# A change to a kernel

A Trainium2 kernel in raw Bass. Each change is traced through the code before it is run; then its result is given, and at the end why.

## The inputs

From the reference program:

~~~python
kernel_name = 'mk_hybrid_d1_jaxref_r4_2da719'
~~~

The reference program's inputs, by name, type and shape:

~~~text
L0_attn_a_x: float32 [2, 2048, 256]
L0_attn_a_qkv_w: float32 [768, 256]
L0_attn_a_proj_w: float32 [256, 256]
L0_attn_a_proj_b: float32 [256]
L0_attn_a_slopes: float32 [16]
L0_attn_b_proj_w: float32 [256, 256]
L0_attn_b_proj_b: float32 [256]
L0_attn_b_wq: float32 [16, 16, 16]
L0_attn_b_wk: float32 [16, 16, 16]
L0_ffn_w_router: float32 [256]
L0_ffn_W1: float32 [256, 1024]
L0_ffn_b1: float32 [1024]
L0_ffn_W2: float32 [1024, 256]
L0_ffn_b2: float32 [256]
~~~

## The kernel

This version passes the check below. Parts that the changes do not touch are left out, as marked.

~~~python
import math
from contextlib import ExitStack, contextmanager
import numpy as np
import concourse.bass as bass
from concourse import mybir
F32 = mybir.dt.float32
BF16 = mybir.dt.bfloat16
I32 = mybir.dt.int32
U32 = mybir.dt.uint32
ALU = mybir.AluOpType
ACT = mybir.ActivationFunctionType
AX = mybir.AxisListType
P = 128
BATCH, SEQ, DM = 2, 2048, 256
TOK = BATCH * SEQ
NT = TOK // P
HEADS, HD = 16, 16
DH = DM // P
# ... lines 19 to 21 left out
CHUNK = 512
NCHUNK = TOK // CHUNK
EPS = 1e-5
Q_PARTS = (0, 0, 0, 1, 1, 2)
# ... lines 26 to 29 left out
UNIT_Q = 2048
QC = UNIT_Q // CHUNK
VW = 32
GROUP = 3
P_SLOTS = 4
# ... lines 35 to 40 left out
def transpose_steps(pe, act, src, dst, ident, psum, tiles, src_ready, copied, done):
    steps = [(quad, half) for quad in range(tiles // 4) for half in range(DH)]
    def on_pe():
        for n, (quad, half) in enumerate(steps):
# ... lines 45 to 48 left out
            for j in range(4):
                last = pe.matmul(psum[:, n % 4, P * j:P * (j + 1)],
                                 src[:, 4 * quad + j, P * half:P * (half + 1)], ident[:, :],
                                 is_transpose=True, start=True, stop=True)
            last.then_inc(done, 1)
    def on_act():
        for n, (quad, half) in enumerate(steps):
# ... lines 56 to 60 left out
def semaphores(nc, phase):
    taken = []
    def sem(name):
        taken.append(nc.alloc_semaphore(f"{phase}_{name}"))
        return taken[-1]
    yield sem
    nc.clear_and_free_semaphores(taken)
# ... lines 68 to 106 stand in the diff
        def _(pe):
            on_pe, _, _ = transpose_steps(pe, None, hs, hT, sh.ident, psum, NT, hs_ready, copied, transposed)
# ... lines 109 to 118 stand in the diff
    for part in range(3):
        dst = scratch[8 * rt:8 * rt + 8, HD * part:HD * (part + 1), SEQ * b:SEQ * (b + 1)]
        eng.dma_start(dst, buf[:, part, :]).then_inc(stored, 16)
def load_queries(eng, dst, part_of, loaded):
    for part in range(3):
        at, times = HD * Q_PARTS.index(part), Q_PARTS.count(part)
        rows = part_of(part)
        eng.dma_start(dst[at:at + HD * times, :], rows.unsqueeze(0).to_broadcast([times] + list(rows.shape))).then_inc(loaded, 16)
def load_keys(eng, dst, rows_of, loaded):
    at = 0
    for n in (3, 2, 1):
        eng.dma_start(dst[at:at + HD * n, :], rows_of(n)).then_inc(loaded, 16)
        at += HD * n
HALVES_SWAPPED = [HD * (i // HD) + (i + HD // 2) % HD for i in range(32)]
def project(nc, sh, name, hT, q_dram, k_dram, rotary):
# ... lines 134 to 138 left out
    with ExitStack() as ctx:
        sb = lambda n, s, d: ctx.enter_context(nc.sbuf_tensor(f"{name}_{n}", s, d))
        sem = ctx.enter_context(semaphores(nc, name))
# ... lines 142 to 173 left out
        block = ctx.enter_context(nc.Block())
# ... lines 175 to 209 left out
        def _(pe):
            pe.wait_ge(loaded, 32)
            if not rotary:
                for n in range(2 * NCHUNK):
# ... lines 214 to 216 left out
                    for a in range(DH):
                        last = pe.matmul(proj[:, n % 4, :], wv[:, a, P * rt:P * (rt + 1)],
# ... lines 219 to 336 left out
FAR_AT = [0, 0, 4, 12]
FAR = 24
SHIFT, NEAR_SHIFT, FAR_SHIFT = 16.0, 44.0, 40.0
LEAST, MOST, MOST_BEFORE = 1e-8, 1e30, 1e20
def attention(nc, sh, name, q_dram, k_dram, keys, scale, distance=False):
    NK = keys // P
    TILES = [(kt, qc) for kt in range(NK) for qc in range(QC)]
    SIZES = groups_of(len(TILES))
    G = len(SIZES)
# ... lines 346 to 358 left out
    with ExitStack() as ctx:
        sb = lambda n, s, d: ctx.enter_context(nc.sbuf_tensor(f"{name}_{n}", s, d))
        sem = ctx.enter_context(semaphores(nc, name))
        Q = sb("Q", [rows_q, 2, UNIT_Q], BF16)
        K = sb("K", [rows_q, 2, keys], BF16)
# ... lines 364 to 370 left out
        S = ctx.enter_context(nc.psum_tensor(f"{name}_S", [P, 2, GROUP, CHUNK], F32))
        O = ctx.enter_context(nc.psum_tensor(f"{name}_O", [P, 2, CHUNK], F32))
        loaded = [sem("loaded0"), sem("loaded1")]
        scored, exped, weighed, used = sem("scored"), sem("exped"), sem("weighed"), sem("used")
        v_ready, out_copied, turned, inverted, normed = (
# ... lines 376 to 381 stand in the diff
        FILLS = 4 if distance else 2
        def load(sp, h, u):
            cols = slice(UNIT_Q * u, UNIT_Q * (u + 1))
            k_cols = cols if keys == SEQ else slice(0, keys)
            load_queries(sp, Q[:, u, :], lambda part: q_dram[h, HD * part:HD * (part + 1), cols], loaded[u])
            load_keys(sp, K[:, u, :], lambda n: k_dram[h, 0:HD * n, k_cols], loaded[u])
            if distance:
# ... lines 389 to 391 left out
            def _(sp):
                for u in range(2):
                    load(sp, 0, u)
            if distance:
                @block.scalar
                def _(act):
                    for h in range(HEADS):
                        act.activation(near[:, h, :], sh.near_d[:], ACT.Exp, bias=sh.shift[:, 1:2],
                                       scale=sh.slope8[:, h:h + 1])
                        act.activation(far[:, h, :], sh.far_d[:], ACT.Exp, bias=sh.shift[:, 2:3],
                                       scale=sh.slope8[:, h:h + 1])
            @block.gpsimd
            def _(pool):
                pool.memset(V[:], 0.0).then_inc(filled, 1)
                pool.wait_ge(filled, 1)
                pool.memset(V[:, :, :, HD:HD + 1], 1.0).then_inc(filled, 1)
                if distance:
                    pool.memset(VF[:], 0.0).then_inc(filled, 1)
                    pool.wait_ge(filled, 3)
                    pool.memset(VF[:, :, :, HD + 1:HD + 2], 1.0).then_inc(filled, 1)
                pool.wait_ge(filled, FILLS)
                if not distance:
                    for u in range(2):
                        pool.tensor_copy(V[:, u, :, 0:HD], sh.V[:, 0:NK, 0:HD]).then_inc(v_ready, 1)
            @block.vector
            def _(dve):
                if distance:
                    dve.memset(K[ROWS:rows_q, :, :], 1.0)
                dve.memset(sh.within[:], 1.0).then_inc(guarded, 1)
                dve.memset(inv[:], 0.0).then_inc(used, P_SLOTS)
                dve.memset(sums[:], 0.0).then_inc(normed, CREDIT)
        block = ctx.enter_context(nc.Block())
        out_v = sh.attn[:, :, :].rearrange("p (u j a) (h d) -> p u a j h d", u=2, j=4, d=HD)
        @block.sync
        def _(sp):
            with sp.Fori(0, HEADS - 1) as i:
                h = sp.snap(i + 1)
                frees = [sp.snap(i * G2 + G * (u + 1)) for u in range(2)]
                for u in range(2):
                    sp.wait_ge(scored, frees[u])
                    load(sp, h, u)
        def scores(pe, i, gg, first):
# ... lines 434 to 438 left out
            for n, (kt, qc) in enumerate(tiles_of(g)):
                r = rows_q if before(kt, qc) else ROWS
                last = pe.matmul(S[:, gg % 2, n, :], K[0:r, u, P * kt:P * (kt + 1)],
                                 Q[0:r, u, CHUNK * qc:CHUNK * (qc + 1)], start=True, stop=True)
            last.then_inc(scored, 1)
        def weigh(pe, i, gg):
# ... lines 445 to 448 left out
            pe.wait_ge(exped, i * G2 + gg + 1)
# ... lines 450 to 453 left out
            for n, (kt, qc) in enumerate(tiles_of(g)):
                v = VF[:, u, FAR_AT[qc] + kt, :] if before(kt, qc) else V[:, u, kt, :]
                last = pe.matmul(O[32 * qc:32 * (qc + 1), u, :], v, probs[:, gg % P_SLOTS, n, :],
                                 start=kt == 0, stop=kt == NK - 1, skip_group_check=True)
            last.then_inc(used, 1)
        def turn(pe, i, u):
            pe.wait_ge(out_copied, i * 2 + u + 1)
            for a in range(4):
                last = pe.matmul(O[:, u, P * a:P * (a + 1)], sums[:, u, P * a:P * (a + 1)], sh.ident[:, :],
                                 is_transpose=True, start=True, stop=True, skip_group_check=True)
# ... lines 464 to 470 stand in the diff
                        scores(pe, i, ahead, False)
# ... lines 472 to 485 stand in the diff
                for gg in range(G2):
                    n = SIZES[gg % G]
                    act.wait_ge(scored, i * G2 + gg + 1)
                    act.wait_ge(used, i * G2 + gg + 1)
                    act.activation(probs[:, gg % P_SLOTS, 0:n, :], S[:, gg % 2, 0:n, :], ACT.Exp,
                                   bias=sh.shift[:, 0:1], scale=scale).then_inc(exped, 1)
        @block.vector
        def _(dve):
            def copy_out(i, u):
                dve.wait_ge(used, i * G2 + G * (u + 1) + P_SLOTS)
                dve.tensor_copy(sums[:, u, :], O[:, u, :]).then_inc(out_copied, 1)
            def normalise(i, u):
                dve.wait_ge(turned, i * 2 + u + 1)
                turned_sums = O[:, u, :].rearrange("p (a j w) -> p a j w", a=4, j=4)
                dve.reciprocal(inv[:, u, :, :].rearrange("p a j -> p a j"), turned_sums[:, :, :, HD]).then_inc(inverted, 1)
                dve.wait_ge(inverted, i * 2 + u + 1)
                def within(column, limit, op):
                    dve.scalar_tensor_tensor(out=sh.within[:, :, :], in0=turned_sums[:, :, :, column], scalar=limit,
                                             in1=sh.within[:, :, :], op0=op, op1=ALU.mult).then_inc(guarded, 1)
# ... lines 505 to 509 left out
                if distance:
# ... lines 511 to 513 left out
                for a in range(4):
                    last = dve.tensor_tensor(out_v[:, u, a, :, i, :], turned_sums[:, a, :, 0:HD], inv_b[:, a],
                                             ALU.mult)
                last.then_inc(normed, 1)
# ... lines 518 to 524 stand in the diff
                        if diagonal(kt, qc):
                            dve.wait_ge(exped, i * G2 + gg + 1)
                            a = kt % QC
                            p = probs[:, gg % P_SLOTS, n, P * a:]
# ... lines 529 to 547 stand in the diff
                def values(i, u):
                    src = sh.V[:, NK * u:NK * (u + 1), :].rearrange("p t (h d) -> p t h d", d=HD)
                    pool.tensor_copy(V[:, u, :, 0:HD], src[:, :, i, :])
                    for qc in range(1, QC):
                        at, n = FAR_AT[qc], QC * qc
                        f = far[:, i, at:at + n].unsqueeze(2)
                        pool.tensor_tensor(VF[:, u, at:at + n, 0:HD], src[:, 0:n, i, :],
                                           f.to_broadcast([P, n, HD]), ALU.mult)
                    pool.tensor_copy(VF[:, u, :, HD:HD + 1], far[:, i, :].unsqueeze(2)).then_inc(v_ready, 1)
                for u in range(2):
                    values(0, u)
                with pool.Fori(1, HEADS) as i:
                    for u in range(2):
                        pool.wait_ge(used, (i - 1) * G2 + G * (u + 1) + P_SLOTS)
                        values(i, u)
def guard(nc, sh, name, distance):
    with ExitStack() as ctx:
        sb = lambda n, s, d: ctx.enter_context(nc.sbuf_tensor(f"{name}_{n}", s, d))
# ... lines 566 to 568 left out
        sem = ctx.enter_context(semaphores(nc, name))
        reduced, step = sem("reduced"), sem("step")
        block = ctx.enter_context(nc.Block())
        @block.vector
        def _(dve):
            dve.tensor_reduce(least[:, 0:1], sh.within[:, :, :], AX.XY, ALU.min).then_inc(step, 1)
            dve.wait_ge(step, 1)
            if distance:
                dve.tensor_reduce(least[:, 1:2], sh.slope8[:, :], AX.X, ALU.min).then_inc(step, 1)
                dve.wait_ge(step, 2)
                dve.scalar_tensor_tensor(out=outside[:], in0=least[:, 1:2], scalar=0.0, in1=least[:, 0:1],
                                         op0=ALU.is_ge, op1=ALU.mult).then_inc(step, 1)
                dve.wait_ge(step, 3)
                dve.tensor_scalar(outside[:], outside[:], -1.0, 1.0, ALU.mult, ALU.add).then_inc(step, 1)
            else:
                dve.tensor_scalar(outside[:], least[:, 0:1], -1.0, 1.0, ALU.mult, ALU.add).then_inc(step, 1)
            dve.wait_ge(reduced, 1)
            dve.tensor_copy(sh.flag[:], anywhere[0:1, :]).then_inc(step, 1)
            dve.wait_ge(step, 5 if distance else 3)
        @block.gpsimd
        def _(pool):
            pool.wait_ge(step, 4 if distance else 2)
            pool.partition_all_reduce(anywhere[:, :], outside[:, :], P, bass.bass_isa.ReduceOp.max).then_inc(reduced, 1)
def general_attention(nc, sh, name, q_dram, k_dram, keys, scale, distance):
# ... lines 593 to 595 left out
    with ExitStack() as ctx:
        sb = lambda n, s, d: ctx.enter_context(nc.sbuf_tensor(f"{name}_{n}", s, d))
        Q = sb("Q", [ROWS, P], BF16)
        K = sb("K", [ROWS, keys], BF16)
        L = sb("L", [P, keys], F32)
# ... lines 601 to 605 left out
        S = ctx.enter_context(nc.psum_tensor(f"{name}_S", [P, 4, CHUNK], F32))
        T = ctx.enter_context(nc.psum_tensor(f"{name}_T", [P, 2, CHUNK], F32))
        O = ctx.enter_context(nc.psum_tensor(f"{name}_O", [P, CHUNK], F32))
        sem = ctx.enter_context(semaphores(nc, name))
        loaded, scored, biased, taken, maxed, exped = (
            sem("loaded"), sem("scored"), sem("biased"), sem("taken"), sem("maxed"), sem("exped"))
        turned, copied, weighed, inverted, finished, table = (
            sem("turned"), sem("copied"), sem("weighed"), sem("inverted"), sem("finished"), sem("table"))
        with nc.Block() as block:
            @block.vector
            def _(dve):
                dve.memset(inv[:], 0.0).then_inc(finished, 1)
        block = ctx.enter_context(nc.Block())
        out_v = sh.attn[:, :, :].rearrange("p (u t) (h d) -> p u t h d", u=2, d=HD)
        v_v = sh.V[:, :, :].rearrange("p (u t) (h d) -> p u t h d", u=2, d=HD)
        def rounds(eng, body, before=None):
# ... lines 622 to 632 left out
        def _(sp):
            q_v = q_dram.rearrange("h r (u t n) -> h r u t n", u=2, n=P)
            k_v = k_dram.rearrange("h r (u n) -> h r u n", u=2)
            def load(h, u, qt, n):
                free = sp.snap(n + 1)
                sp.wait_ge(finished, free)
                load_queries(sp, Q, lambda part: q_v[h, HD * part:HD * (part + 1), u, qt, :], loaded)
                load_keys(sp, K, lambda m: k_v[h, 0:HD * m, u, :] if keys == SEQ else k_dram[h, 0:HD * m, :], loaded)
            rounds(sp, load)
        @block.tensor
        def _(pe):
            def round_(h, u, qt, n):
                pe.wait_ge(loaded, n * 96 + 96)
                for half in range(NHALF):
                    if half:
                        pe.wait_ge(taken, n * NHALF + half)
                    for j in range(4):
                        at = UNIT_Q * half + CHUNK * j
                        last = pe.matmul(S[:, j, :], Q[:, :], K[:, at:at + CHUNK], start=True, stop=True)
                    last.then_inc(scored, 1)
                pe.wait_ge(exped, n + 1)
                def weigh(quad):
                    pe.wait_ge(copied, n * NQUAD + quad + 1)
                    for j in range(4):
                        kt = 4 * quad + j
                        v = v_v[:, u, kt, h, :] if keys == SEQ else v_v[:, kt // QT, kt % QT, h, :]
                        last = pe.matmul(O[:, 0:HD], probsT[:, quad % 2, P * j:P * (j + 1)], v,
                                         start=kt == 0, stop=kt == keys // P - 1)
                    last.then_inc(weighed, 1)
                for quad in range(NQUAD):
                    for j in range(4):
                        at = CHUNK * quad + P * j
                        last = pe.matmul(T[:, quad % 2, P * j:P * (j + 1)], L[:, at:at + P], sh.ident[:, :],
                                         is_transpose=True, start=True, stop=True)
# ... lines 667 to 672 left out
        def _(act):
            def round_(h, u, qt, n):
                act.wait_ge(maxed, n + 1)
                act.activation(L[:, :], L[:, :], ACT.Exp, bias=neg_max[:, :], accum_out=total[:, :]).then_inc(exped, 1)
                for quad in range(NQUAD):
                    act.wait_ge(turned, n * NQUAD + quad + 1)
                    if quad >= 2:
                        act.wait_ge(weighed, n * NQUAD + quad - 1)
                    act.activation(probsT[:, quad % 2, :], T[:, quad % 2, :], ACT.Copy).then_inc(copied, 1)
            rounds(act, round_)
        @block.vector
        def _(dve):
# ... lines 685 to 710 left out
            rounds(dve, round_, (lambda: dve.wait_ge(table, 2)) if distance else None)
        if distance:
            @block.gpsimd
            def _(pool):
                flag = pool.value_load(sh.flag[0:1, 0:1], min_val=0, max_val=1)
                with pool.If(flag > 0):
                    pool.iota(ahead[:, :], pattern=[[1, 2 * SEQ]], base=-SEQ, channel_multiplier=-1,
                              allow_small_or_imprecise_dtypes=True).then_inc(table, 1)
                    pool.wait_ge(table, 1)
                    pool.tensor_scalar(ahead[:, :], ahead[:, :], 0.0, None, ALU.min).then_inc(table, 1)
                with pool.Else():
                    pass
def project_out(nc, sh):
    with ExitStack() as ctx:
        sb = lambda n, s, d: ctx.enter_context(nc.sbuf_tensor("po_" + n, s, d))
        sem = ctx.enter_context(semaphores(nc, "po_"))
        w = sb("w", [P, DH, DM], F32)
        bias = sb("bias", [P, DM], F32)
        T = sb("T", [P, DH, TOK], F32)
        psum = ctx.enter_context(nc.psum_tensor("po_ps", [P, 4, CHUNK], F32))
# ... lines 731 to 736 stand in the diff
        def _(sp):
            sp.dma_start(w[:], sh.dram["wo"].rearrange("(a p) n -> p a n", p=P)).then_inc(loaded, 16)
            sp.dma_start(bias[:], sh.dram["bo"].rearrange("(o n) -> o n", o=1).to_broadcast([P, DM])).then_inc(loaded, 16)
        @block.tensor
        def _(pe):
            on_pe, _, steps = transpose_steps(pe, None, sh.attn, T, sh.ident, psum, NT, lambda e, q: None,
                                              copied, transposed)
            on_pe()
            pe.wait_ge(loaded, 32)
            for t in range(NT):
                if t % 4 == 0:
                    pe.wait_ge(copied, 2 * (t // 4 + 1))
                if t >= 4:
                    pe.wait_ge(added, t - 3)
                for a in range(DH):
                    last = pe.matmul(acc[:, t % 4, 0:DM], T[:, a, P * t:P * (t + 1)], w[:, a, :],
                                     start=a == 0, stop=a == DH - 1)
                last.then_inc(done, 1)
        @block.scalar
        def _(act):
            _, on_act, _ = transpose_steps(None, act, sh.attn, T, sh.ident, psum, NT, None, copied, transposed)
            on_act()
        @block.gpsimd
        def _(pool):
            pool.wait_ge(loaded, 32)
            for t in range(NT):
                pool.tensor_tensor(sh.x[:, t, :], sh.x[:, t, :], bias[:], ALU.add).then_inc(biased, 1)
        @block.vector
        def _(dve):
            for t in range(NT):
# ... lines 767 to 784 stand in the diff
    HALF = BT // 2
    NF = FF // P
    BC = KEEP // CHUNK
    CT = CHUNK // P
    TURNS = DH * KT // 4
    with ExitStack() as ctx:
        sb = lambda n, s, d: ctx.enter_context(nc.sbuf_tensor(f"{name}_{n}", s, d))
        pb = lambda n, s: ctx.enter_context(nc.psum_tensor(f"{name}_{n}", s, F32))
        sem = ctx.enter_context(semaphores(nc, name))
        w_router = sb("w_router", [P, DM], F32)
        w1 = sb("w1", [P, DH, FF], F32)
# ... lines 796 to 803 stand in the diff
        hs = sb("hs", [P, NT, DM], F32)
        prod = sb("prod", [P, 2, DM], F32)
        scores = sb("scores", [P, NT], F32)
        gate = sb("gate", [P, NT], F32)
        scoresT = sb("scoresT", [BT, BATCH, P], F32)
        all_scores = sb("all_scores", [P, BATCH, SEQ], F32)
        compared = sb("compared", [P, 2, SEQ], BF16)
        tied = sb("tied", [P, 2, P], F32)
        counts = sb("counts", [P, NT, 3], F32)
        rank = sb("rank", [P, NT], F32)
        out_of = sb("out_of", [P, NT], F32)
        index = sb("index", [P, NT], U32)
        kept = sb("kept", [P, BATCH, KT, DM], F32)
        keptT = sb("keptT", [P, DH, KEEP], F32)
        hidden = sb("hidden", [P, 2, NF, CHUNK], F32)
        gathered = sb("gathered", [P, NT, DM], F32)
# ... lines 820 to 828 stand in the diff
        scattered = [sem(f"scattered{b}") for b in range(BATCH)]
        kept_loaded = [sem(f"kept_loaded{b}") for b in range(BATCH)]
        filled, drained, downed, biased = sem("filled"), sem("drained"), sem("downed"), sem("biased")
        stored = [sem(f"stored{b}") for b in range(BATCH)]
        gather_cleared = sem("gather_cleared")
        gathered_sem = [sem(f"gathered{n}") for n in range(2 * BATCH)]
# ... lines 835 to 840 stand in the diff
            sp.dma_start(w1[:], sh.dram["w1"].rearrange("(a p) n -> p a n", p=P)).then_inc(w1_loaded, 16)
            sp.dma_start(b1[:], sh.dram["b1"]).then_inc(w1_loaded, 16)
            sp.dma_start(w2[:], sh.dram["w2"].rearrange("(f p) n -> p f n", p=P)).then_inc(w2_loaded, 16)
            sp.dma_start(b2[:], sh.dram["b2"].rearrange("(o n) -> o n", o=1).to_broadcast([P, DM])).then_inc(w2_loaded, 16)
            def spread_scores(b):
                flat = sh.dram["scores"][SEQ * b:SEQ * (b + 1)]
                sp.wait_ge(scores_copied, b + 1)
                sp.dma_start(flat.rearrange("(t p) -> t p", p=P), scoresT[:, b, :]).then_inc(written[b], 16)
                sp.wait_ge(written[b], 16)
                sp.dma_start(all_scores[:, b, :], flat.rearrange("(o n) -> o n", o=1).to_broadcast([P, SEQ])).then_inc(spread[b], 16)
            def load_kept(b):
                sp.wait_ge(scattered[b], 16 * BT)
                sp.dma_start(kept[:, b, :, :], sh.dram[f"kept{b}"].rearrange("(s p) n -> p s n", p=P)).then_inc(kept_loaded[b], 16)
            def store_updates(b):
                sp.wait_ge(biased, KT * (b + 1))
                sp.dma_start(sh.dram[f"update{b}"].rearrange("(s p) n -> p s n", p=P), kept[:, b, :, :]).then_inc(stored[b], 16)
# ... lines 857 to 861 left out
            if last_layer:
                out_v = sh.dram["out"].rearrange("(t p) c -> p t c", p=P)
                for g in range(2 * BATCH):
                    tiles = slice(HALF * g, HALF * (g + 1))
                    sp.wait_ge(updated, HALF * (g + 1))
                    sp.dma_start(out_v[:, tiles, :], sh.x[:, tiles, :]).then_inc(out_done, 16)
                sp.wait_ge(out_done, 2 * BATCH * 16)
            for b in range(BATCH):
# ... lines 870 to 892 stand in the diff
                    dve.wait_ge(hs_done, t + 1)
                    if t >= 2:
                        dve.wait_ge(scored, t - 1)
                    dve.tensor_tensor_reduce(out=prod[:, t % 2, :], in0=hs[:, t, :], in1=w_router[:, :],
                                             scale=1.0, scalar=0.0, op0=ALU.mult, op1=ALU.add,
# ... lines 898 to 929 stand in the diff
                dve.tensor_tensor(sh.x[:, tiles, :], sh.x[:, tiles, :], hs[:, tiles, :], ALU.add).then_inc(summed, 1)
            def add_bias(c):
                for n in range(CT * c, CT * (c + 1)):
                    dve.wait_ge(downed, n + 1)
                    dve.tensor_tensor(kept[:, n // KT, n % KT, :], down[:, n % 4, 0:DM], b2[:], ALU.add).then_inc(biased, 1)
            def update(g):
                dve.wait_ge(gathered_sem[g], HALF * 16)
# ... lines 937 to 954 stand in the diff
            sum_batch(0)
            dve.wait_ge(spread[1], 16)
# ... lines 957 to 965 left out
            dve.wait_ge(gated, 1)
            dve.wait_ge(summed, 2)
# ... lines 968 to 982 stand in the diff
                return up[:, n % 4, :]
            def turn_kept(b):
                pe.wait_ge(kept_loaded[b], 16)
                for k in range(TURNS):
                    n = BANKS_B * b + k
                    out = bank(n)
                    a, first = k % DH, 4 * (k // DH)
                    for j in range(4):
                        last = pe.matmul(out[:, P * j:P * (j + 1)], kept[:, b, first + j, P * a:P * (a + 1)],
                                         sh.ident[:, :], is_transpose=True, start=True, stop=True)
                    last.then_inc(filled, 1)
                pe.wait_ge(drained, BANKS_B * b + TURNS)
            def up_chunk(c):
                b, at = c // BC, CHUNK * (c % BC)
                for f in range(NF):
                    out = bank(BANKS_B * b + TURNS + NF * (c % BC) + f)
                    for a in range(DH):
                        last = pe.matmul(out, w1[:, a, P * f:P * (f + 1)], keptT[:, a, at:at + CHUNK],
                                         start=a == 0, stop=a == DH - 1)
                    last.then_inc(filled, 1)
            def down_chunk(c):
                b = c // BC
                pe.wait_ge(drained, BANKS_B * b + TURNS + NF * (c % BC + 1))
                for n in range(CT * c, CT * (c + 1)):
                    if n >= 4:
                        pe.wait_ge(biased, n - 3)
                    for f in range(NF):
                        last = pe.matmul(down[:, n % 4, 0:DM], hidden[:, c % 2, f, P * (n % CT):P * (n % CT + 1)],
                                         w2[:, f, :], start=f == 0, stop=f == NF - 1)
                    last.then_inc(downed, 1)
            pe.wait_ge(w1_loaded, 32)
            pe.wait_ge(w2_loaded, 32)
            pe.wait_ge(scores_copied, BATCH)
            for b in range(BATCH):
                turn_kept(b)
                for c in range(BC * b, BC * (b + 1)):
                    up_chunk(c)
                for c in range(BC * b, BC * (b + 1)):
# ... lines 1021 to 1030 stand in the diff
                    n = BANKS_B * b + k
                    a, first = k % DH, 4 * (k // DH)
                    act.wait_ge(filled, n + 1)
                    act.activation(keptT[:, a, P * first:P * (first + 4)], up[:, n % 4, :], ACT.Copy).then_inc(drained, 1)
# ... lines 1035 to 1041 left out
                                       bias=b1[:, f:f + 1]).then_inc(drained, 1)
                if b == 0:
                    act.wait_ge(scored, NT)
# ... lines 1045 to 1050 stand in the diff
                    pool.wait_ge(indexed, g + 1)
                    for t in range(HALF * g, HALF * (g + 1)):
                        pool.indirect_dma_start(
                            out=sh.dram[f"kept{b}"], out_offset=bass.IndirectOffsetOnAxis(index[:, t:t + 1], 0),
                            in_=hs[:, t, :], in_offset=None, bounds_check=KEEP - 1,
                            oob_is_err=False).then_inc(scattered[b], 16)
            pool.wait_ge(gather_cleared, 1)
            for b in range(BATCH):
                pool.wait_ge(stored[b], 16)
                for g in range(2 * b, 2 * b + 2):
                    for t in range(HALF * g, HALF * (g + 1)):
                        pool.indirect_dma_start(
                            out=gathered[:, t, :], out_offset=None, in_=sh.dram[f"update{b}"],
                            in_offset=bass.IndirectOffsetOnAxis(index[:, t:t + 1], 0), bounds_check=KEEP - 1,
# ... lines 1065 to 1070 stand in the diff
    with ExitStack() as ctx:
        sb = lambda n, s, d: ctx.enter_context(nc.sbuf_tensor(n, s, d))
        sh.x = sb("x", [P, NT, DM], F32)
        sh.ident = sb("ident_sb", [P, P], F32)
# ... lines 1075 to 1094 stand in the diff
                    sh.near_d = actx.enter_context(nc.sbuf_tensor("near_d", [P, CHUNK], F32))
                    sh.far_d = actx.enter_context(nc.sbuf_tensor("far_d", [P, FAR], F32))
                sh.V = actx.enter_context(nc.sbuf_tensor(f"V{layer}", [P, NT, DM], F32))
                with nc.sbuf_tensor(f"hT{layer}", [P, DH, TOK], F32) as hT:
                    with nc.sbuf_tensor(f"h{layer}", [P, NT, DM], F32) as h:
                        layer_norm(nc, sh, f"ln{layer}", h, hT)
                    project_scope(nc, sh, layer, hT)
                sh.attn = actx.enter_context(nc.sbuf_tensor(f"attn{layer}", [P, NT, DM], F32))
# ... lines 1103 to 1120 left out
def lay_out(v):
# ... lines 1122 to 1144 left out
    for r, name in enumerate(("wq", "wk")):
        for h in range(HEADS):
            at = HD * (h % 8)
# ... lines 1148 to 1160 left out
    dram = {n: nc.dram_tensor("in_" + n, list(arrays[n].shape), mybir.dt.from_np(arrays[n].dtype),
                              kind="ExternalInput").ap() for n in INPUTS}
    dram["out"] = nc.dram_tensor("out_0", [TOK, DM], F32, kind="ExternalOutput").ap()
    for n, (shape, dt) in SCRATCH.items():
        dram[n] = nc.dram_tensor("scratch_" + n, shape, dt).ap()
# ... lines 1166 to 1174 left out
~~~

## The check

Each version is built for the chip and then run in the instruction-level simulator with its race detector on. The run must end, and the outputs must be finite and agree with the reference within bounds. A version can fail by a data race, a semaphore race, a deadlock, NaN or inf, wrong values, a read of memory that it has not written, or a refusal by the build. The simulator fills memory that was never written with NaN and refuses most reads of bytes that still belong to an earlier tile.

## Change 1, to the kernel above

~~~diff
--- before.py
+++ after.py
@@ -68,39 +68,32 @@
     nc.all_engine_barrier()
 class Shared:
     pass
+def statistics(dve, sh, tiles, stats_done):
+    for t in tiles:
+        dve.bn_stats(sh.stats[:, t, :], sh.x[:, t, :]).then_inc(stats_done, 1)
+    dve.wait_ge(stats_done, tiles.stop)
+    for t in tiles:
+        dve.bn_aggr(sh.mv[:, t, :], sh.stats[:, t, :])
 def layer_norm(nc, sh, name, hs, hT):
-    GT = 8
     with ExitStack() as ctx:
         sb = lambda n, s, d: ctx.enter_context(nc.sbuf_tensor(f"{name}_{n}", s, d))
         sem = ctx.enter_context(semaphores(nc, name))
-        stats = sb("stats", [P, NT, 6], F32)
-        mv = sb("mv", [P, NT, 2], F32)
         var = sb("var", [P, NT], F32)
         std = sb("std", [P, NT], F32)
         rstd = sb("rstd", [P, NT], F32)
         psum = ctx.enter_context(nc.psum_tensor(f"{name}_ps", [P, 4, CHUNK], F32))
-        stats_done, mv_done, var_done, std_done = sem("stats"), sem("mv"), sem("var"), sem("std")
+        var_done, std_done = sem("var"), sem("std")
         rstd_done, hs_done, copied, transposed = sem("rstd"), sem("hs"), sem("copied"), sem("tr")
         block = ctx.enter_context(nc.Block())
         @block.vector
         def _(dve):
-            for g in range(NT // GT):
-                span = slice(GT * g, GT * (g + 1))
-                for t in range(GT * g, GT * (g + 1)):
-                    dve.bn_stats(stats[:, t, :], sh.x[:, t, :]).then_inc(stats_done, 1)
-                dve.wait_ge(stats_done, GT * (g + 1))
-                for t in range(GT * g, GT * (g + 1)):
-                    dve.bn_aggr(mv[:, t, :], stats[:, t, :]).then_inc(mv_done, 1)
-                dve.wait_ge(mv_done, GT * (g + 1))
-                dve.tensor_scalar(var[:, span], mv[:, span, 1], EPS, None, ALU.add).then_inc(var_done, 1)
-            for g in range(NT // GT):
-                span = slice(GT * g, GT * (g + 1))
-                dve.wait_ge(std_done, g + 1)
-                dve.reciprocal(rstd[:, span], std[:, span]).then_inc(rstd_done, 1)
-                dve.wait_ge(rstd_done, g + 1)
-                for t in range(GT * g, GT * (g + 1)):
-                    dve.tensor_scalar(hs[:, t, :], sh.x[:, t, :], mv[:, t, 0:1], rstd[:, t:t + 1],
-                                      ALU.subtract, ALU.mult).then_inc(hs_done, 1)
+            dve.tensor_scalar(var[:], sh.mv[:, :, 1], EPS, None, ALU.add).then_inc(var_done, 1)
+            dve.wait_ge(std_done, 1)
+            dve.reciprocal(rstd[:], std[:]).then_inc(rstd_done, 1)
+            dve.wait_ge(rstd_done, 1)
+            for t in range(NT):
+                dve.tensor_scalar(hs[:, t, :], sh.x[:, t, :], sh.mv[:, t, 0:1], rstd[:, t:t + 1],
+                                  ALU.subtract, ALU.mult).then_inc(hs_done, 1)
         def hs_ready(pe, quad):
             pe.wait_ge(hs_done, 4 * (quad + 1))
         @block.tensor
@@ -109,10 +102,8 @@
             on_pe()
         @block.scalar
         def _(act):
-            for g in range(NT // GT):
-                span = slice(GT * g, GT * (g + 1))
-                act.wait_ge(var_done, g + 1)
-                act.activation(std[:, span], var[:, span], ACT.Sqrt).then_inc(std_done, 1)
+            act.wait_ge(var_done, 1)
+            act.activation(std[:], var[:], ACT.Sqrt).then_inc(std_done, 1)
             _, on_act, _ = transpose_steps(None, act, hs, hT, sh.ident, psum, NT, hs_ready, copied, transposed)
             on_act()
 def store_parts(eng, scratch, rt, b, buf, stored):
@@ -376,6 +367,7 @@
             sem("v_ready"), sem("out_copied"), sem("turned"), sem("inverted"), sem("normed"))
         filled, v_copied = sem("filled"), sem("v_copied")
         guarded = sem("guarded")
+        TURN_AT, COPY_AT = 6, 1
         LOADS = 16 * (7 if distance else 6)
         GUARDS = 3 if distance else 2
         CREDIT = 2
@@ -464,7 +456,7 @@
             last.then_inc(turned, 1)
         @block.tensor
         def _(pe):
-            def head(i, last):
+            def head(i, first, last):
                 for gg in range(G2):
                     ahead = gg + LEAD
                     if ahead < G2:
@@ -472,14 +464,17 @@
                     elif not last:
                         scores(pe, i + 1, ahead - G2, False)
                     weigh(pe, i, gg)
-                    if gg == G + 6:
+                    if gg == TURN_AT and not first:
+                        turn(pe, i - 1, 1)
+                    if gg == G + TURN_AT:
                         turn(pe, i, 0)
-                turn(pe, i, 1)
             for gg in range(LEAD):
                 scores(pe, 0, gg, True)
-            with pe.Fori(0, HEADS - 1) as i:
-                head(i, False)
-            head(HEADS - 1, True)
+            head(0, True, False)
+            with pe.Fori(1, HEADS - 1) as i:
+                head(i, False, False)
+            head(HEADS - 1, False, True)
+            turn(pe, HEADS - 1, 1)
         @block.scalar
         def _(act):
             with act.Fori(0, HEADS) as i:
@@ -518,7 +513,7 @@
             def next_values(i, u):
                 src = sh.V[:, :, :].rearrange("p t (h d) -> p t h d", d=HD)
                 dve.tensor_scalar(V[:, u, :, 0:HD], src[:, :, i + 1, :], 1.0, None, ALU.mult).then_inc(v_ready, 1)
-            def head(i, last):
+            def head(i, first, last):
                 for gg in range(G2):
                     u, g = gg // G, gg % G
                     for n, (kt, qc) in enumerate(tiles_of(g)):
@@ -529,19 +524,24 @@
                             dve.scalar_tensor_tensor(out=p, in0=p, scalar=math.exp(-NEAR_SHIFT),
                                                      in1=near[:, i, 0:CHUNK - P * a], op0=ALU.mult,
                                                      op1=ALU.mult).then_inc(weighed, 1)
-                    if gg == G:
+                    if gg == COPY_AT and not first:
+                        copy_out(i - 1, 1)
+                        if not distance:
+                            next_values(i - 1, 1)
+                    if gg == TURN_AT + 1 and not first:
+                        normalise(i - 1, 1)
+                    if gg == G + COPY_AT:
                         copy_out(i, 0)
                         if not distance and not last:
                             next_values(i, 0)
-                    if gg == G + 7:
+                    if gg == G + TURN_AT + 1:
                         normalise(i, 0)
-                copy_out(i, 1)
-                if not distance and not last:
-                    next_values(i, 1)
-                normalise(i, 1)
-            with dve.Fori(0, HEADS - 1) as i:
-                head(i, False)
-            head(HEADS - 1, True)
+            head(0, True, False)
+            with dve.Fori(1, HEADS - 1) as i:
+                head(i, False, False)
+            head(HEADS - 1, False, True)
+            copy_out(HEADS - 1, 1)
+            normalise(HEADS - 1, 1)
         if distance:
             @block.gpsimd
             def _(pool):
@@ -731,6 +731,7 @@
         acc = ctx.enter_context(nc.psum_tensor("po_acc", [P, 4, CHUNK], F32))
         loaded, copied, transposed, done, added, biased = (
             sem("loaded"), sem("copied"), sem("transposed"), sem("done"), sem("added"), sem("biased"))
+        stats_done = sem("stats_done")
         block = ctx.enter_context(nc.Block())
         on_pe, on_act, steps = None, None, None
         @block.sync
@@ -767,18 +768,23 @@
                 dve.wait_ge(done, t + 1)
                 dve.wait_ge(biased, t + 1)
                 dve.tensor_tensor(sh.x[:, t, :], sh.x[:, t, :], acc[:, t % 4, 0:DM], ALU.add).then_inc(added, 1)
+                if t % 4 == 3:
+                    dve.wait_ge(added, t + 1)
+                    statistics(dve, sh, range(t - 3, t + 1), stats_done)
 def add_attention(nc, sh):
     with semaphores(nc, "aa") as sem:
-        added = sem("added")
+        added, stats_done = sem("added"), sem("stats_done")
+        half = NT // 2
         with nc.Block() as block:
             @block.vector
             def _(dve):
-                half = NT // 2
                 for n in range(2):
                     tiles = slice(half * n, half * (n + 1))
                     dve.tensor_tensor(sh.x[:, tiles, :], sh.x[:, tiles, :], sh.attn[:, tiles, :],
                                       ALU.add).then_inc(added, 1)
-                dve.wait_ge(added, 2)
+                for n in range(2):
+                    dve.wait_ge(added, n + 1)
+                    statistics(dve, sh, range(half * n, half * (n + 1)), stats_done)
 def feed_forward(nc, sh, name, last_layer):
     BT = NT // BATCH
     KT = KEEP // P
@@ -796,8 +802,6 @@
         w2 = sb("w2", [P, NF, DM], F32)
         b1 = sb("b1", [P, NF], F32)
         b2 = sb("b2", [P, DM], F32)
-        stats = sb("stats", [P, NT, 6], F32)
-        mv = sb("mv", [P, NT, 2], F32)
         var = sb("var", [P, NT], F32)
         std = sb("std", [P, NT], F32)
         rstd = sb("rstd", [P, NT], F32)
@@ -820,9 +824,10 @@
         up = pb("up", [P, 4, CHUNK])
         down = pb("down", [P, 4, CHUNK])
         router_loaded, w1_loaded, w2_loaded = sem("router_loaded"), sem("w1_loaded"), sem("w2_loaded")
-        stats_done, mv_done, var_done, std_done = sem("stats_done"), sem("mv_done"), sem("var_done"), sem("std_done")
+        stats_done, var_done, std_done = sem("stats_done"), sem("var_done"), sem("std_done")
         rstd_done, hs_done, scored = sem("rstd_done"), sem("hs_done"), sem("scored")
         turned, scores_copied, counts_cleared = sem("turned"), sem("scores_copied"), sem("counts_cleared")
+        passed = sem("passed")
         written = [sem(f"written{b}") for b in range(BATCH)]
         spread = [sem(f"spread{b}") for b in range(BATCH)]
         counted, ranked, indexed = sem("counted"), sem("ranked"), sem("indexed")
@@ -835,6 +840,9 @@
         gated, summed, updated, out_done = sem("gated"), sem("summed"), sem("updated"), sem("out_done")
         block = ctx.enter_context(nc.Block())
         BANKS_B = TURNS + BC * NF
+        COUNTED = [2 * t + max(t - BT - 1, 0) for t in range(NT + 1)]
+        RANKED = [0, 3, 6, 8, 10]
+        BEHIND = DM + P
         @block.sync
         def _(sp):
             sp.dma_start(w_router[:], sh.dram["wr"].rearrange("(o n) -> o n", o=1).to_broadcast([P, DM])).then_inc(router_loaded, 16)
@@ -870,23 +878,9 @@
                 sp.wait_ge(stored[b], 16)
         @block.vector
         def _(dve):
-            def statistics(b):
-                tiles = range(BT * b, BT * (b + 1))
-                for t in tiles:
-                    dve.bn_stats(stats[:, t, :], sh.x[:, t, :]).then_inc(stats_done, 1)
-                dve.wait_ge(stats_done, BT * (b + 1))
-                for t in tiles:
-                    dve.bn_aggr(mv[:, t, :], stats[:, t, :]).then_inc(mv_done, 1)
-                dve.wait_ge(mv_done, BT * (b + 1))
-                span = slice(BT * b, BT * (b + 1))
-                dve.tensor_scalar(var[:, span], mv[:, span, 1], EPS, None, ALU.add).then_inc(var_done, 1)
             def normalise(b):
-                span = slice(BT * b, BT * (b + 1))
-                dve.wait_ge(std_done, b + 1)
-                dve.reciprocal(rstd[:, span], std[:, span]).then_inc(rstd_done, 1)
-                dve.wait_ge(rstd_done, b + 1)
                 for t in range(BT * b, BT * (b + 1)):
-                    dve.tensor_scalar(hs[:, t, :], sh.x[:, t, :], mv[:, t, 0:1], rstd[:, t:t + 1],
+                    dve.tensor_scalar(hs[:, t, :], sh.x[:, t, :], sh.mv[:, t, 0:1], rstd[:, t:t + 1],
                                       ALU.subtract, ALU.mult).then_inc(hs_done, 1)
             def score(b):
                 for t in range(BT * b, BT * (b + 1)):
@@ -898,32 +892,41 @@
                                              accum_out=scores[:, t:t + 1]).then_inc(scored, 1)
             def copy_scores(b):
                 dve.wait_ge(turned, b + 1)
-                dve.tensor_copy(scoresT[:, b, :], down[0:BT, b, 0:P]).then_inc(scores_copied, 1)
+                dve.tensor_copy(scoresT[:, b, :], down[0:BT, b, DM:DM + P]).then_inc(scores_copied, 1)
+            def higher(t, at):
+                b = t // BT
+                dve.tensor_scalar(compared[:, t % 2, at:SEQ], all_scores[:, b, at:SEQ], scores[:, t:t + 1], None,
+                                  ALU.is_gt, ALU.add, accum_out=counts[:, t, 1:2]).then_inc(counted, 1)
+            def ties(t, at):
+                dve.scalar_tensor_tensor(out=tied[:, t % 2, :], in0=all_scores[:, t // BT, at:at + P],
+                                         scalar=scores[:, t:t + 1], in1=sh.earlier[:], op0=ALU.is_equal,
+                                         op1=ALU.mult, accum_out=counts[:, t, 2:3]).then_inc(counted, 1)
             def count(t):
                 b, at = t // BT, P * (t % BT)
-                own, mine = all_scores[:, b, :], scores[:, t:t + 1]
                 if t >= 2:
-                    dve.wait_ge(counted, 3 * (t - 1))
-                if at:
-                    dve.tensor_scalar(compared[:, t % 2, 0:at], own[:, 0:at], mine, None, ALU.is_ge, ALU.add,
-                                      accum_out=counts[:, t, 0:1]).then_inc(counted, 1)
-                else:
-                    dve.memset(compared[:, t % 2, 0:1], 0.0).then_inc(counted, 1)
-                    dve.wait_ge(counted, 3 * t + 1)
-                dve.tensor_scalar(compared[:, t % 2, at:SEQ], own[:, at:SEQ], mine, None, ALU.is_gt, ALU.add,
-                                  accum_out=counts[:, t, 1:2]).then_inc(counted, 1)
-                dve.scalar_tensor_tensor(out=tied[:, t % 2, :], in0=own[:, at:at + P], scalar=mine,
-                                         in1=sh.earlier[:], op0=ALU.is_equal, op1=ALU.mult,
-                                         accum_out=counts[:, t, 2:3]).then_inc(counted, 1)
+                    dve.wait_ge(counted, COUNTED[t - 1])
+                    if b == 0:
+                        dve.wait_ge(passed, t - 1)
+                if b and at:
+                    dve.tensor_scalar(compared[:, t % 2, 0:at], all_scores[:, b, 0:at], scores[:, t:t + 1], None,
+                                      ALU.is_ge, ALU.add, accum_out=counts[:, t, 0:1]).then_inc(counted, 1)
+                higher(t, at)
+                ties(t, at)
             def rank_half(g):
                 tiles = slice(HALF * g, HALF * (g + 1))
                 for t in range(HALF * g, HALF * (g + 1)):
                     count(t)
-                dve.wait_ge(counted, 3 * HALF * (g + 1))
+                dve.wait_ge(counted, COUNTED[HALF * (g + 1)])
                 dve.tensor_reduce(rank[:, tiles], counts[:, tiles, :], AX.X, ALU.add).then_inc(ranked, 1)
-                dve.wait_ge(ranked, 2 * g + 1)
+                if g < 2:
+                    first = max(HALF * g, 1)
+                    dve.wait_ge(ranked, RANKED[g] + 1)
+                    dve.wait_ge(passed, min(HALF * (g + 1) - 1, BT - 1))
+                    dve.tensor_tensor(rank[:, first:tiles.stop], rank[:, first:tiles.stop],
+                                      down[:, 2 * g, BEHIND + first:BEHIND + tiles.stop], ALU.subtract).then_inc(ranked, 1)
+                dve.wait_ge(ranked, RANKED[g + 1] - 1)
                 dve.tensor_scalar(out_of[:, tiles], rank[:, tiles], float(KEEP), float(16 * SLOTS), ALU.is_ge, ALU.mult).then_inc(ranked, 1)
-                dve.wait_ge(ranked, 2 * g + 2)
+                dve.wait_ge(ranked, RANKED[g + 1])
                 dve.tensor_tensor(index[:, tiles], rank[:, tiles], out_of[:, tiles], ALU.add).then_inc(indexed, 1)
             def sum_batch(b):
                 tiles = slice(BT * b, BT * (b + 1))
@@ -937,18 +940,19 @@
                 for t in range(HALF * g, HALF * (g + 1)):
                     dve.scalar_tensor_tensor(out=sh.x[:, t, :], in0=gathered[:, t, :], scalar=gate[:, t:t + 1],
                                              in1=sh.x[:, t, :], op0=ALU.mult, op1=ALU.add).then_inc(updated, 1)
-            dve.memset(counts[:], 0.0).then_inc(counts_cleared, 1)
-            statistics(0)
+            dve.tensor_scalar(var[:], sh.mv[:, :, 1], EPS, None, ALU.add).then_inc(var_done, 1)
+            dve.wait_ge(std_done, 1)
+            dve.reciprocal(rstd[:], std[:]).then_inc(rstd_done, 1)
+            dve.wait_ge(rstd_done, 1)
             normalise(0)
             dve.wait_ge(router_loaded, 16)
             score(0)
             copy_scores(0)
-            statistics(1)
-            dve.wait_ge(counts_cleared, 1)
+            normalise(1)
+            dve.wait_ge(counts_cleared, 1 + BT)
             dve.wait_ge(spread[0], 16)
             rank_half(0)
             rank_half(1)
-            normalise(1)
             score(1)
             copy_scores(1)
             dve.wait_ge(hs_done, NT)
@@ -968,15 +972,30 @@
             update(0)
             update(1)
             add_bias(3)
-            update(2)
-            update(3)
+            if not last_layer:
+                dve.wait_ge(updated, BT)
+                statistics(dve, sh, range(0, BT), stats_done)
+            for g in (2, 3):
+                update(g)
+                if not last_layer:
+                    dve.wait_ge(updated, HALF * (g + 1))
+                    statistics(dve, sh, range(HALF * g, HALF * (g + 1)), stats_done)
             dve.wait_ge(updated, NT)
         @block.tensor
         def _(pe):
-            for b in range(BATCH):
+            def turn_scores(b):
                 pe.wait_ge(scored, BT * (b + 1))
-                pe.matmul(down[0:BT, b, 0:P], scores[:, BT * b:BT * (b + 1)], sh.ident[:, :], is_transpose=True,
-                          start=True, stop=True).then_inc(turned, 1)
+                pe.matmul(down[0:BT, b, DM:DM + P], scores[:, BT * b:BT * (b + 1)], sh.ident[:, :],
+                          is_transpose=True, start=True, stop=True).then_inc(turned, 1)
+            turn_scores(0)
+            for t in range(BT - 1):
+                pe.wait_ge(counted, COUNTED[t + 1] - 1)
+                for later in range(t + 1, BT):
+                    last = pe.matmul(down[:, later // HALF * 2, BEHIND + later:BEHIND + later + 1],
+                                     compared[:, t % 2, P * later:P * (later + 1)], sh.ones[:, :],
+                                     start=t == 0, stop=t == later - 1, skip_group_check=True)
+                last.then_inc(passed, 1)
+            turn_scores(1)
             def bank(n):
                 if n >= 4:
                     pe.wait_ge(drained, n - 3)
@@ -1021,10 +1040,8 @@
                     down_chunk(c)
         @block.scalar
         def _(act):
-            for b in range(BATCH):
-                span = slice(BT * b, BT * (b + 1))
-                act.wait_ge(var_done, b + 1)
-                act.activation(std[:, span], var[:, span], ACT.Sqrt).then_inc(std_done, 1)
+            act.wait_ge(var_done, 1)
+            act.activation(std[:], var[:], ACT.Sqrt).then_inc(std_done, 1)
             act.wait_ge(w1_loaded, 32)
             for b in range(BATCH):
                 for k in range(TURNS):
@@ -1045,6 +1062,10 @@
                     act.activation(gate[:], scores[:], ACT.Sigmoid).then_inc(gated, 1)
         @block.gpsimd
         def _(pool):
+            pool.memset(counts[:], 0.0).then_inc(counts_cleared, 1)
+            pool.wait_ge(counts_cleared, 1)
+            for t in range(BT):
+                pool.memset(counts[:, t, 0:1], float(P * t)).then_inc(counts_cleared, 1)
             pool.memset(gathered[:], 0.0).then_inc(gather_cleared, 1)
             for b in range(BATCH):
                 for g in range(2 * b, 2 * b + 2):
@@ -1065,6 +1086,30 @@
                             oob_is_err=False).then_inc(gathered_sem[g], 16)
 INPUTS = ["x", "wqk", "wv", "cos", "sin", "slopes", "near_d", "far_d", "back", "wo", "bo",
           "wb", "bb", "bb_col", "wqk_heads", "wr", "w1", "b1", "w2", "b2", "ident", "earlier"]
+def load_tokens(nc, sh):
+    PARTS = 4
+    with semaphores(nc, "load") as sem:
+        part_loaded = [sem(f"part_loaded{n}") for n in range(PARTS)]
+        constants_loaded, stats_done = sem("constants_loaded"), sem("stats_done")
+        tiles = [range(NT // PARTS * n, NT // PARTS * (n + 1)) for n in range(PARTS)]
+        with nc.Block() as block:
+            @block.sync
+            def _(sp):
+                x_v = sh.dram["x"].rearrange("(t p) c -> p t c", p=P)
+                for n in range(PARTS):
+                    span = slice(tiles[n].start, tiles[n].stop)
+                    sp.dma_start(sh.x[:, span, :], x_v[:, span, :]).then_inc(part_loaded[n], 16)
+                sp.dma_start(sh.ident[:], sh.dram["ident"]).then_inc(constants_loaded, 16)
+                sp.dma_start(sh.earlier[:], sh.dram["earlier"]).then_inc(constants_loaded, 16)
+                sp.wait_ge(constants_loaded, 32)
+            @block.vector
+            def _(dve):
+                for n, value in enumerate((-SHIFT, NEAR_SHIFT, FAR_SHIFT)):
+                    dve.memset(sh.shift[:, n:n + 1], value)
+                dve.memset(sh.ones[:], 1.0)
+                for n in range(PARTS):
+                    dve.wait_ge(part_loaded[n], 16)
+                    statistics(dve, sh, tiles[n], stats_done)
 def build(nc, dram, stop_after=99):
     sh = Shared()
     sh.dram = dram
@@ -1075,20 +1120,12 @@
         sh.earlier = sb("earlier_sb", [P, P], F32)
         sh.slope8 = sb("slope8", [P, HEADS], F32)
         sh.shift = sb("shift", [P, 3], F32)
+        sh.stats = sb("stats", [P, NT, 6], F32)
+        sh.mv = sb("mv", [P, NT, 2], F32)
+        sh.ones = sb("ones", [P, 1], BF16)
         sh.within = sb("within", [P, 4, 4], F32)
         sh.flag = sb("flag", [1, 1], I32)
-        x_loaded = ctx.enter_context(nc.semaphore("x_loaded"))
-        with nc.Block() as block:
-            @block.sync
-            def _(sp):
-                sp.dma_start(sh.x[:], dram["x"].rearrange("(t p) c -> p t c", p=P)).then_inc(x_loaded, 16)
-                sp.dma_start(sh.ident[:], dram["ident"]).then_inc(x_loaded, 16)
-                sp.dma_start(sh.earlier[:], dram["earlier"]).then_inc(x_loaded, 16)
-                sp.wait_ge(x_loaded, 48)
-            @block.vector
-            def _(dve):
-                for n, value in enumerate((-SHIFT, NEAR_SHIFT, FAR_SHIFT)):
-                    dve.memset(sh.shift[:, n:n + 1], value)
+        load_tokens(nc, sh)
         for layer in range(2):
             with ExitStack() as actx:
                 if layer == 0:
~~~

### Trace

1. Hunks in order.
 - New `statistics` writes `sh.stats` and `sh.mv`, with semaphore `stats_done`. `layer_norm` loses its own stats and uses one `var`/`std`/`rstd` pass.
 - `attention` gains `TURN_AT, COPY_AT = 6, 1`. PE `head` and DVE `head` move the u=1 turn, copy and normalise of head i-1 into head i. This touches `O` bank 1, `sums`, `V[:, 1]`, `out_copied`, `turned`, `normed` and `v_ready`.
 - `project_out` and `add_attention` append `statistics`.
 - `feed_forward` drops `stats`/`mv` and adds `passed`, `COUNTED`, `RANKED` and `BEHIND`. The score transpose moves to columns 256:384 of `down` banks 0 and 1. New PE matmuls go into `down` banks 0 and 2 from column 384. Pool fills `counts`. Statistics run at the end of the first layer's block.
 - `load_tokens` loads x in four parts. `sh.stats`, `sh.mv` and `sh.ones` are new.

2. `statistics`: `dve.wait_ge(stats_done, tiles.stop)`. In `load_tokens` the ranges are 0..8, 8..16, 16..24 and 24..32, so the cumulative counts are 8, 16, 24 and 32. In `project_out` they are 4, 8, ..., 32; in `add_attention` 16 and 32; in `feed_forward` 16, 24 and 32. All agree with one increment per `bn_stats`. Each x read has a guard: `part_loaded[n]`, `added` t+1, `added` n+1, or `updated`. `bn_aggr` carries no increment, but its readers are in later blocks, after the closing `nc.all_engine_barrier()` of the semaphore scope. `sh.ones` is written in the load block, so it is also there before its first use.

3. Does the deferred u=1 turn deadlock? Trip i=1: DVE handles gg=0 and 1, then `copy_out(0, 1)` waits for `used` 2G+4. The last weigh of head 0 gives that, counting the credit of 4. PE reaches `turn(pe, 0, 1)` after weigh gg=6, with `out_copied` due at 2. DVE passes gg=2..6, whose weighted probabilities PE needs, and blocks at gg=7 on `turned` 2. To get there it needs exp gg=7, which wants `used` for gg<=3 only. PE has those weighs behind it, so no cycle forms.

4. Does any data of head i-1 get overwritten? `O[:, 1, :]` is next written by weigh at gg=G. For 64 tiles in threes, G=22, so normalise at gg=7 precedes it in DVE order. The wait inside `weigh` is left out, but increments still come in the order (0,0), (0,1), (1,0). `next_values(i - 1, 1)` writes head i's values at gg=1, after `copy_out` has waited for head i-1's last weigh, and PE needs them at gg=G. Trip 15 includes that call. The tail does `copy_out(15, 1)`, `turn`, `normalise`. Bank 1 is read by DVE while PE writes bank 0, which is a different bank.

5. Constants in `feed_forward`. `COUNTED[16]`=32, `[17]`=34, `[18]`=37 and `[32]`=64+15=79. By hand: 16 tiles of 2, one of 2 (at=0), fifteen of 3, giving 79. `RANKED`: halves 0 and 1 give three increments each (3, 6), halves 2 and 3 give two (8, 10). `counts_cleared` reaches 1+16=17, which is the awaited value. These all close.

6. Is `compared[:, t % 2]` overwritten while PE reads it? For t=2, DVE waits for `passed` 1, so trip 0 is complete. For t=16, `rank_half(1)` has waited for `passed` 15. PE trip t waits for `COUNTED[t + 1] - 1` = 2t+1, the increment of `higher(t)`. Trip 14 wants 29, which `higher(14)` gives. No cycle arises, since DVE needs only trips up to t-2.

7. Bank conflicts. `rank_half(0)` reads bank 0 after `passed` 7. PE trip 7 writes only later=8..15, bank 2. `rank_half(1)` reads bank 2 after all 15 trips. `turn_scores(1)` uses bank 1. `copy_scores(0)` reads bank 0 before DVE raises `counted`, and trip 0 waits for `counted` 1. Clean. The subtraction has one PSUM input, and columns up to 399 lie inside 512. The bf16 matmul with 128 output rows and one column is legal.

8. Does the arithmetic fit? `compared[p, q]` is 1 where score q exceeds score p. Summed over p by `ones`, it counts earlier tokens below q. `P * t` minus that sum is the number of earlier tokens at least as high. The intent is right if each column accumulates over all t < later.

9. Does each column accumulate? The lines are `start=t == 0, stop=t == later - 1` into `down[:, later // HALF * 2, BEHIND + later:...]`. At t=0, later=1..7 go to bank 0, every one with start. The Trainium skill's PSUM page states that such a matmul clears the written-bits over the whole 2 KiB bank on the quadrants it writes, here all four. So later=2 sets column 386's bit and later=3 clears it. After trip 0 only column 391 in bank 0 and column 399 in bank 2 have bits set.

10. Trip t=1, later=2, start False: column 386's bit is clear, so the matmul overwrites and the tile 0 count is lost. The same happens to later=3..6 and 8..14. Column 385 is finished at t=0 and keeps its data, and later=7 and 15 are right. In trip 2 the bits set in trip 1 stay, so later sums add properly. `skip_group_check=True` removes a complaint, not the clearing. The `O` groups in attention lie in separate quadrants (`32 * qc`), so they do not suffer the same clearing.

11. Consequence in layer 0, batch 0: for tokens of tiles 2..6 and 8..14 the subtraction is short by the number of tile 0 tokens below them. For a top token that is most of 128, so its rank is too high by roughly a hundred. The low ranks are then reached only by tiles 0, 1, 7 and 15, so slots near 0 stay empty and some other ranks are shared. The scatter writes `kept0` by `index`, and `load_kept` reads the whole tensor. Rows that no token reached are never written before this first use and hold NaN. `load_kept` then reads this NaN, ahead of `turn_kept` and the up matmuls. No token's index names an empty slot in the gather, so the output itself might stay finite and merely be wrong, but NaN does turn up on the way. The allocation lines of `SCRATCH` are partly left out; the printed `nc.dram_tensor("scratch_" + n, ...)` gives no initial contents.

12. Space: `sh.stats`, `sh.mv` and `sh.ones` add about 1 KiB per partition outside `feed_forward`. The total cannot be formed from the printed lines.

13. Weighing: synchronisation closes everywhere that is printed. The written-bits fault is certain on every schedule, since PE writes in program order. It first shows as NaN rows of `kept0` in layer 0, ahead of any comparison of outputs. Wrong finite values would be the face of the same fault if NaN on the way went unnoticed.

Verdict before the run: it produces NaN or inf (chance of passing: 7 in 100).

### Result

The version failed with a data race.

~~~text
RaceCondition: Single-core race (core 0)
WRITE(scratch_kept0) without proper synchronization with prior op WRITE(scratch_kept0) that updates ff0_scattered0 to 16, but this WRITE only waited on ff0_scattered0 >= 0. Both are SDMA packets (numbered per (queue, engine) ring, over the whole run, in the order their producers registered them): prior is packet #0 on SWDGE queue 0 (qPoolDynamic) engine 4; current is packet #2 on SWDGE queue 0 (qPoolDynamic) engine 0: different SDMA engines of one queue, and nothing but a waited semaphore orders packets across engines. Remedy: wait the earlier DMA's semaphore before issuing the later one, or k [cut]
Prior Instruction I-5647 :  PL DMACopy out=[dt.float32@scratch_kept0_set:[[256, 1024], [1, 256]]] in=[dt.float32@ff0_hs_set:[[8192, 128], [1, 256]], dt.uint32@ff0_index_set:[[32, 128], [1, 1]], R[Pool_val_1023_5645]] queue=qPoolDynamic mode=Copy oob_is_err=False cce_op=AluOpType.bypass single_packet=False ant_dge_precooked=False  update:S[ff0_scattered0]+=16
Current Instruction I-5653 :  PL DMACopy out=[dt.float32@scratch_kept0_set:[[256, 1024], [1, 256]]] in=[dt.float32@ff0_hs_set+512:[[8192, 128], [1, 256]], dt.uint32@ff0_index_set+2:[[32, 128], [1, 1]], R[Pool_val_1023_5651]] queue=qPoolDynamic mode=Copy oob_is_err=False cce_op=AluOpType.bypass single_packet=False ant_dge_precooked=False  update:S[ff0_scattered0]+=16
~~~

## Trying a fix

Steps 9 to 11 found it: the ranks that step 11 calls shared are the race. The prior write I-5647 scatters tile 0 (`ff0_hs`), the current I-5653 tile 2 (`+512`, 512/256), the first miscounted tile; both hit one row of `scratch_kept0`. The remedy text is cut.

~~~diff
--- before.py
+++ after.py
@@ -994,5 +994,6 @@
                     last = pe.matmul(down[:, later // HALF * 2, BEHIND + later:BEHIND + later + 1],
                                      compared[:, t % 2, P * later:P * (later + 1)], sh.ones[:, :],
-                                     start=t == 0, stop=t == later - 1, skip_group_check=True)
+                                     start=t == 0 and later in (1, HALF), stop=t == later - 1,
+                                     skip_group_check=True)
                 last.then_inc(passed, 1)
             turn_scores(1)
~~~

In trip 0 only later=1 (bank 0) and later=8 (bank 2) now clear bits. The other columns find theirs clear, overwrite, and add from trip 1 on, so ranks become unique and the scatters disjoint. The old transpose columns keep their data, and no count or space total changes. The risk is a fault hidden behind this one, in the end-of-layer statistics or in layer 1, which the failed run never reached; the printed counts there close. Chance of passing: 85 in 100.

The patched version passed the check.

The run confirms that one start per bank gives ranks under which the race is gone and the outputs agree; the patched version was not run on a chip. The patch cures the fault, adds no wait and gives up nothing of the change. The cause's "both hit one row" is an inference: the message prints no row.

## Why change 1 failed

The Trainium skill's PSUM page gives the deciding rule: a starting matmul clears the written-bits of its whole bank on the quadrants it writes, so of the groups that are open at the same time on one bank and quadrant only the first one issued may start. Groups in other quadrants, and groups that begin after the earlier ones have ended, are free to start. Before the change no PE group took part in these counts. The scatters carried no wait between them then either; unique values of `index` kept their rows apart. A chip would be harmed by the same bit rule, with wrong ranks and unordered writes to one row (not run).

The trace in hindsight. Steps 9 and 10 found the real defect, but step 11 followed it to the wrong symptom. It wrote that "some other ranks are shared" and then went on to the empty rows and NaN. What shared ranks do to the scatter was not checked. In the printed code `pool.indirect_dma_start(` runs for t in turn, with only `.then_inc(scattered[b], 16)` and no wait on it. As the message puts it, nothing but a waited semaphore orders packets across engines. These writes come before `sp.wait_ge(scattered[b], 16 * BT)`, so a collision is met before any empty row is read.

Step 13's "synchronisation closes everywhere that is printed" is false for that reason: no step listed that the unwaited scatters depend on unique indices. Step 13's "It first shows as NaN rows of `kept0`" is false as well: the fault first shows as two unordered writes to `scratch_kept0`. The failed run never reached the NaN path, and the patched version has unique ranks. The other counts hold: `COUNTED` 32 and 79, `RANKED` 3, 6, 8, 10, and, in the failing version, bits left only at columns 391 and 399 after trip 0.

To carry over. When a change alters how scatter indices are computed, check whether unwaited scatters rely on those indices being unique, and follow any counting error to the scatter before its later readers. Where several accumulating groups on separate columns are open at once in one PSUM bank and quadrant, let only the first matmul issued there start. On trn2 another sound form is to zero the region first and start none of them.
